# A change to a kernel

A Trainium2 kernel in raw Bass. Each change is traced through the code before it is run; then its result is given, and at the end why.

## The inputs

From the reference program:

~~~python
kernel_name = 'mk_gnn_preln_d4_gnn_r16_e0aee0'
~~~

The reference program's inputs, by name, type and shape:

~~~text
x: float32 [6250, 16]
src: int32 [206250]
dst: int32 [206250]
edge_attr_16: float32 [206250, 16]
edge_attr_6: float32 [206250, 6]
L0_gnn_W_gcn: float32 [16, 48]
L0_gnn_W1: float32 [48, 32]
L0_gnn_b1: float32 [32]
L0_gnn_W2: float32 [32, 16]
L0_gnn_b2: float32 [16]
L1_gnn_W1: float32 [6, 64]
L1_gnn_b1: float32 [64]
L1_gnn_W2: float32 [64, 256]
L1_gnn_b2: float32 [256]
L1_gnn_bias: float32 [16]
L1_gnn_gamma: float32 [16]
L1_gnn_beta: float32 [16]
L2_gnn_W1: float32 [64, 32]
L2_gnn_b1: float32 [64]
L2_gnn_W2: float32 [16, 64]
L2_gnn_b2: float32 [16]
L3_gnn_W_msg: float32 [16, 256]
L3_gnn_b_msg: float32 [256]
L3_gnn_W_attn: float32 [16, 256]
L3_gnn_b_attn: float32 [256]
~~~

## The kernel

This version passes the check below. Parts that the changes do not touch are left out, as marked.

~~~python
from contextlib import ExitStack
import concourse.bass as bass
from concourse import mybir
from concourse.alu_op_type import AluOpType as ALU
F32 = mybir.dt.float32
BF16 = mybir.dt.bfloat16
F16 = mybir.dt.float16
I32 = mybir.dt.int32
ACT = mybir.ActivationFunctionType
AX = mybir.AxisListType
P = 128
N = 6250
C = -(-N // P)
NP = C * P
E = 206250
L = -(-E // P)
D = 16
J = 26
NB = L // J
QB = 4
LQ = 440
NQ = P * LQ
NBQ = LQ // QB
# ... lines 24 to 29 stand in the diff
SKIP = 8192
SKIP_EDGE = 1 << 18
EPS = 1e-5
NC = 7
NBLK = 8
GW = 4
NPIECE = 3
GP = 3
JP = J - GP * GW
assert NB * J == L and NB % 2 == 0 and NBQ * QB == LQ and NBQ % 2 == 0 and EQ * 4 == P * L
assert P * L + 3 * (N + 1) <= 4 * NQ
class Chain:
    def __init__(self, eng, sem):
        self.eng, self.sem, self.n, self.base = eng, sem, 0, 0
    def do(self, ins):
        ins.then_inc(self.sem, 1)
        self.n += 1
        return self.n
    def wait(self, n):
        self.eng.wait_ge(self.sem, self.base + n)
    def sync(self):
        self.eng.wait_ge(self.sem, self.base + self.n)
    def to(self, ins):
        self.do(ins)
        self.sync()
    def tell(self, sem):
        self.sync()
        self.eng.sem_inc(sem, 1)
    def loop(self, i, per):
        self.start, self.per, self.base = self.n, per, i * per
    def end(self, turns):
        assert self.n - self.start == self.per, (self.n - self.start, self.per)
        self.n, self.base = self.start + turns * self.per, 0
def gnn_kernel(nc, a, out):
    ctx = ExitStack()
    def sb(name, shape, dt=F32, c=ctx):
        return c.enter_context(nc.sbuf_tensor(name, shape, dt))
    def ps(name, shape, c, dt=F32):
        return c.enter_context(nc.psum_tensor(name, shape, dt))
    def sem(name, c=ctx):
        return c.enter_context(nc.semaphore(name))
    def dram(name, shape, dt=F32):
        return nc.dram_tensor(name, shape, dt, kind="Internal").ap()
    tab = [dram(f"tab{k}", ((NP, NP, NP, 2 * NP)[k], (D, 2 * D, T2, 2 * D)[k])) for k in range(4)]
    runs = [dram(f"runs{k}", (P * L, D)) for k in range(3)]
    corr = [dram(f"corr{k}", (NP, D)) for k in range(3)]
    starts = dram("starts", (P * L, T2))
    states = dram("states", (NQ, S3))
    quad_rows = dram("quad_rows", (NQ + LQ, 4))
# ... lines 79 to 84 stand in the diff
        ones = sb("ones", [P, P])
        iota_f = sb("iota_f", [P, P])
        iota_b = sb("iota_b", [P, P], BF16)
        x = sb("x", [P, C, D])
# ... lines 89 to 91 left out
        same = sb("same", [P, L])
# ... lines 93 to 103 left out
        src_lo = sb("src_lo", [P, L])
        src_hi = sb("src_hi", [P, L])
# ... lines 106 to 119 left out
        srci = sb("srci", [P, L], I32)
# ... lines 121 to 128 left out
        def by_node(t):
            return t.rearrange("(c p) f -> p c f", p=P)
        def stage(name):
            c = ExitStack()
# ... lines 133 to 139 stand in the diff
                return sem(f"{name}_{n}")
            used.append(sem(f"{name}_{n}", sems))
            return used[-1]
        used, sems = [], ExitStack()
# ... lines 144 to 146 left out
                def _(e):
                    for s in used:
                        e.sem_clear(s)
# ... lines 150 to 156 left out
        def count(e, to, digits):
            for j in range(J):
                mm = e.matmul(to[:, 0:C], digits[:, j, 0:P], digits[:, j, P:P + C],
                              start=False, stop=False, skip_group_check=True)
            return mm
        class At:
            def __init__(self, k, i=None):
                self.k, self.i, self.b = k, i, k % 2
            def of(self, per, more):
                return self.k * per + more if self.i is None else self.i * (2 * per) + (self.k * per + more)
            def half(self, per, more):
                return self.k // 2 * per + more if self.i is None else self.i * per + (self.k // 2 * per + more)
            def cols(self, size=J, more=0):
                return bass.ds(self.of(size, more), size)
            def plus(self, d):
                return At(self.k + d, self.i)
        def walk(e, n, step, ch=None, per=0, head=0, tail=2):
# ... lines 174 to 187 left out
        c, sbl, psl, seml = stage("prep")
        with c:
# ... lines 190 to 204 left out
            digits = [sbl(f"digits{b}", [P, J, P + C], BF16) for b in range(2)]
# ... lines 206 to 211 left out
            s_in, s_zero, s_zd, s_pool, s_clear, s_v, s_mm, s_dig, s_rows = seml(
                "in", "zero", "zd", "pool", "clear", "v", "mm", "dig", "rows")
            s_diag, s_thr, s_cnt, s_cum, s_deg, s_sqrt = seml("diag", "thr", "cnt", "cum", "deg", "sqrt")
            with nc.Block() as block:
                @block.sync
                def _(e):
# ... lines 218 to 225 left out
                    part = L * T2 // 6
# ... lines 227 to 347 left out
                def _(e):
                    e.wait_ge(s_deg, 2)
                    e.activation(dinv[:, :], v1[:, :], ACT.Sqrt).then_inc(s_sqrt, 1)
# ... lines 351 to 470 left out
        def turn_wait(e, s, value):
            e.wait_ge(s, value)
            e.sem_inc(s_turns, 1)
        def indices(idx, b):
            return bass.IndirectOffsetOnAxis(ap=idx[:, b:b + 1], axis=0)
        def scan_block(e, ch, cols, msg, run, before):
            for f in range(D):
                ch.do(e.tensor_tensor_scan(run[:, :, f], same[:, cols], msg[:, :, f], before[:, J - 1, f:f + 1],
                                           ALU.mult, ALU.add))
# ... lines 480 to 492 left out
                    def _(e):
                        e.transpose(pa[0:D, 0:P], last, ident[:, :]).then_inc(s_t, 1)
                        e.wait_ge(s_sh, 1)
                        e.transpose(pb[:, 0:D], shifted[:, :], ident[0:D, 0:D]).then_inc(s_back, 1)
# ... lines 497 to 521 left out
                    def _(e):
                        e.wait_ge(s_cd, 16)
                        e.dma_start(more[:, :, :], by_node(corr[k])).then_inc(s_more, 16)
        norm_and_table(0)
        c, sbl, psl, seml = stage("gcn")
# ... lines 527 to 543 left out
                seml(f"{n}0", f"{n}1") for n in ("rows", "got", "run", "st", "kept"))
# ... lines 545 to 598 left out
                    def high_digits(at):
                        e.wait_ge(s_mm, at.of(1, 1))
                        one_hot(e, digits[at.b][:, :, P:], src_hi, at.cols(), C).then_inc(s_hi, 1)
# ... lines 602 to 697 left out
                    def step(at):
                        moved(at, GP - 1)
                        for g in range(GP):
                            low_digits(at, J * g // GP, J * (g + 1) // GP)
                            if at.k < NB - 1 and g < GP - 1:
                                moved(at.plus(1), g)
# ... lines 704 to 710 left out
        c, sbl, psl, seml = stage("gcn_nodes")
        with c:
            G = 7
# ... lines 714 to 724 left out
                def _(e):
                    for t, n in ((Wg[:, :], "L0_gnn_W_gcn"), (W1[:, :], "L0_gnn_W1"),
                                 (b1[:, :], "L0_gnn_b1"), (W2[0:32, :], "L0_gnn_W2"), (W2[32:33, :], "L0_gnn_b2")):
                        e.dma_start(t, a[n]).then_inc(s_w, 16)
# ... lines 729 to 776 left out
                def _(e):
                    e.wait_ge(s_w, 80)
                    with e.Fori(0, C // G) as i:
                        for q, (lo, hi) in enumerate(split):
                            e.wait_ge(s_u, i * 2 + (q + 1))
                            e.activation(uT[0:32, lo * P:hi * P], pu[q][0:32, 0:(hi - lo) * P], ACT.Relu,
                                         bias=b1[:, 0:1]).then_inc(s_ut, 1)
        renew_semaphores()
        norm_and_table(1)
        c, sbl, psl, seml = stage("nnconv")
# ... lines 787 to 791 left out
        JN = J - GN * GW
        NG = -(-J // 4)
        with c:
# ... lines 795 to 819 left out
            with nc.Block() as block:
# ... lines 821 to 954 left out
                    def step(at):
                        for q in range(QT):
                            rectified(at, q)
                            if q < GN:
                                moved(at, q)
# ... lines 960 to 970 left out
                def _(e):
# ... lines 972 to 1012 left out
                    def total(at, g):
                        n = min(4 * g + 4, J) - 4 * g
                        e.wait_ge(s_msg, at.of(NG, g + 3))
                        return ch.do(e.tensor_reduce(msg[at.b][:, 4 * g:4 * g + n, :], prod[g % 3][:, 0:n, :, :], AX.X, ALU.add))
                    def step(at):
                        more = at.k < NB - 1
                        e.wait_ge(s_kept[at.b], at.half(1, 1))
# ... lines 1020 to 1040 left out
        c, sbl, psl, seml = stage("bn")
        with c:
            bias, gamma, beta = (sbl(n, [P, D]) for n in ("bias", "gamma", "beta"))
            part, mean, std = (sbl(n, [P, D]) for n in ("part", "mean", "std"))
            pm, pv = psl("m"), psl("v")
            s_w, s_v, s_p, s_m, s_std = seml("w", "v", "p", "m", "std")
            def bc_n(t):
                return t[:, None, :].to_broadcast([P, C, D])
            with nc.Block() as block:
                @block.sync
                def _(e):
                    for t, n in ((bias, "bias"), (gamma, "gamma"), (beta, "beta")):
                        e.dma_start(t[:, :], a[f"L1_gnn_{n}"].to_broadcast([P, D])).then_inc(s_w, 16)
                @block.tensor
                def _(e):
                    for k, t in enumerate((pm, pv)):
                        e.wait_ge(s_p, k + 1)
                        e.matmul(t[:, 0:D], ones[:, :], part[:, :], start=True, stop=True).then_inc(s_m, 1)
                @block.scalar
                def _(e):
                    e.wait_ge(s_m, 2)
                    e.activation(std[:, :], pv[:, 0:D], ACT.Sqrt, bias=eps[:, 0:1], scale=1.0 / N).then_inc(s_std, 1)
                @block.vector
                def _(e):
# ... lines 1065 to 1068 left out
                    e.wait_ge(s_w, 48)
# ... lines 1070 to 1085 left out
                    ch.to(e.tensor_tensor(agg[:, :, :], agg[:, :, :], bc_n(beta), ALU.add))
                    ch.to(e.tensor_tensor(x[:, :, :], x[:, :, :], agg[:, :, :], ALU.add))
        renew_semaphores()
        norm_and_table(2)
# ... lines 1090 to 1103 stand in the diff
            dots = sbl("dots", [P, JH, 7])
            cc = sbl("cc", [P, JH, 2])
# ... lines 1106 to 1126 stand in the diff
            parts = ((0, NG // 2 + 1), (NG // 2 + 1, NG))
            JA = 2 * parts[0][1]
            with nc.Block() as block:
                @block.sync
# ... lines 1131 to 1198 stand in the diff
                        for j in range(2):
# ... lines 1200 to 1207 stand in the diff
                                          start=False, stop=False, skip_group_check=True)
                        mm.then_inc(s_used, 1)
                    def phase(at, part, sums=()):
                        groups = range(*parts[part])
                        steps, sums = len(groups) + 2, list(sums)
                        if part == 0:
                            turn_wait(e, s_held, at.of(1, 1))
                        n = 16 * (JA, J - JA)[part]
                        turn_wait(e, s_got[part][at.b], at.half(n, n))
                        for t in range(steps):
                            for make, g in ((turned, t), (hidden, t - 1), (vectors, t - 2)):
                                if 0 <= g < len(groups):
                                    make(at, groups[g])
                            while sums and len(sums) * steps > JH * (steps - 1 - t):
                                add(*sums.pop(0))
# ... lines 1223 to 1234 stand in the diff
                        if at.k < NB - 1:
                            phase(at.plus(1), 1, first)
                        else:
# ... lines 1238 to 1247 left out
                @block.scalar
                def _(e):
                    e.wait_ge(s_one, 1)
# ... lines 1251 to 1346 stand in the diff
                             tt(prod[:, :, 2:4, :], V[:, :, :, :], both(xs)),
                             tt(prod[:, :, 4:6, :], V[:, :, :, :], both(xd)),
                             tt(prod[:, :, 6, :], u, w)],
# ... lines 1350 to 1355 left out
                            [tt(second[:, :, 0], second[:, :, 0], cc[:, :, 1]), tt(second[:, :, 1], second[:, :, 1], cc[:, :, 0]),
                             tt(term[:, :, :, :], first[:, :, :, None].to_broadcast(two), V[:, :, :, :])],
                            [tt(m, g4[:, :, :, 0:D], term[:, :, :, :], ALU.subtract)],
# ... lines 1359 to 1412 stand in the diff
            with nc.Block() as block:
                @block.vector
                def _(e):
# ... lines 1416 to 1423 left out
        c, sbl, psl, seml = stage("quads")
        with c:
# ... lines 1426 to 1432 left out
            begun = sbl("begun", [P, LQ, 4])
# ... lines 1434 to 1442 left out
            edge_f, left = sbl("edge_f", [P, LQ]), sbl("left", [P, LQ])
# ... lines 1444 to 1446 left out
            s_v, s_zero, s_zd, s_pool, s_nq, s_cum, s_row, s_put, s_ld, s_thr, s_end, s_sh, s_back = seml(
                "v", "zero", "zd", "pool", "nq", "cum", "row", "put", "ld", "thr", "end", "sh", "back")
            with nc.Block() as block:
                @block.sync
                def _(e):
# ... lines 1452 to 1455 left out
                    e.dma_start(quad_rows[NQ:NQ + 1, :], ones[0:1, 0:4]).then_inc(s_zd, 16)
                    e.dma_start(tab[3][NP:, :].rearrange("(p c) f -> p (c f)", p=P), plain[:, :]).then_inc(s_zd, 16)
                    e.wait_ge(s_put, 16 * C)
                    e.wait_ge(s_zd, 64)
                    e.dma_start(begun[:, :, :], quad_rows[0:NQ, :].rearrange("(p l) f -> p l f", p=P)).then_inc(s_ld, 16)
# ... lines 1461 to 1463 left out
                def _(e):
                    e.iota(edge_i[:, :], pattern=[[4, LQ]], base=0, channel_multiplier=4 * LQ).then_inc(s_pool, 1)
                    e.iota(lane_i[:, :], pattern=[[0, 1]], base=0, channel_multiplier=LQ).then_inc(s_pool, 1)
                    e.wait_ge(s_zd, 32)
                    e.wait_ge(s_row, 1)
                    for q in range(C):
                        e.indirect_dma_start(out=quad_rows, out_offset=indices(first_quad, q), in_=row[:, q, :],
                                             in_offset=None, bounds_check=NQ - 1, oob_is_err=False).then_inc(s_put, 16)
                @block.tensor
                def _(e):
                    e.wait_ge(s_nq, 1)
                    e.matmul(pcum[:, 0:C], tri[:, :], nq[:, :], start=True, stop=True)
                    e.matmul(ptot[:, 0:C], ones[:, :], nq[:, :], start=True, stop=True).then_inc(s_cum, 1)
                    e.wait_ge(s_end, 1)
                    e.matmul(pthr[:, 0:P], ones[:, :], diag[:, :], start=True, stop=True)
                    e.transpose(pe[0:3, 0:P], ends[:, :], ident[:, :]).then_inc(s_thr, 1)
                    e.wait_ge(s_sh, 1)
                    e.transpose(pc[:, 0:3], shifted[:, :], ident[0:3, 0:3]).then_inc(s_back, 1)
# ... lines 1482 to 1574 left out
        c, sbl, psl, seml = stage("attn")
        CH = D * D
        E4 = 4 * QB
        with c:
# ... lines 1579 to 1587 left out
            T = [sb(f"attn_T{b}", [P, QB, 4, 2 * CH], c=banks) for b in range(2)]
# ... lines 1589 to 1638 left out
                    def step(at):
                        sources(at)
                        if at.k < NBQ - 2:
                            lines(at.plus(2))
# ... lines 1643 to 1822 left out
            G = 7
# ... lines 1824 to 1856 left out
                def _(e):
                    e.wait_ge(s_put, 16)
                    e.dma_start(more[:, :, :], by_node(merged)).then_inc(s_more, 16)
                    e.wait_ge(s_more, 16)
                @block.scalar
                def _(e):
                    e.wait_ge(s_d, 1)
                    e.activation(ea[:, :, :], ea[:, :, :], ACT.Exp).then_inc(s_ex, 1)
                    e.activation(eb[:, :, :], eb[:, :, :], ACT.Exp).then_inc(s_ex, 1)
                    e.wait_ge(s_d, 2)
                    e.activation(e1[:, :], e1[:, :], ACT.Exp).then_inc(s_ex, 1)
                    e.activation(e2[:, :], e2[:, :], ACT.Exp).then_inc(s_ex, 1)
# ... lines 1869 to 1931 left out
        c, sbl, psl, seml = stage("store")
        s_out, = seml("out")
        with nc.Block() as block:
            @block.sync
            def _(e):
                e.dma_start(out, x[:, :, :]).then_inc(s_out, 16)
                e.wait_ge(s_out, 16)
# ... lines 1939 to 1946 left out
    got = {k: np.asarray(v) for k, v in inputs.items()}
# ... lines 1948 to 1952 left out
        one = np.zeros((P * L + 4, RW), np.float32)
        one[:E, 0:D], one[:, D], one[:P * L, D + 2] = v, 1.0, src.view(np.float32)
        return np.concatenate([one[r:r + P * L].reshape(EQ, 4 * RW) for r in range(4)])
    src = np.concatenate([got["src"], np.full(pad, NP - 1, np.int32)])
# ... lines 1957 to 1980 left out
~~~

## The check

Each version is built for the chip and then run in the instruction-level simulator with its race detector on. The run must end, and the outputs must be finite and agree with the reference within bounds. A version can fail by a data race, a semaphore race, a deadlock, NaN or inf, wrong values, a read of memory that it has not written, or a refusal by the build. The simulator fills memory that was never written with NaN and refuses most reads of bytes that still belong to an earlier tile.

## Change 1, to the kernel above

~~~diff
--- before.py
+++ after.py
@@ -24,6 +24,8 @@
 EQ = P * L // 4
 RW = 32
 SKIP_QUAD = 1 << 18
+NLO = P // D
+NHI = NP // NLO
 T2 = 18
 S3 = 3 * 256
 BIG = 1e30
@@ -79,6 +81,7 @@
     merged = dram("merged", (NP, T2))
     src_key = dram("src_key", (L, P), F16)
     src_blk8 = dram("src_blk8", (L, P), F16)
+    sent_rows = dram("sent_rows", (NHI, P))
     with ctx:
         ident = sb("ident", [P, P])
         tri = sb("tri", [P, P])
@@ -133,7 +136,7 @@
             return (c, lambda n, s, dt=F32: sb(f"{name}_{n}", s, dt, c),
                     lambda n: ps(f"{name}_{n}", [P, 512], c),
                     lambda *names: [semaphore(name, n) for n in names])
-        by_indirect = {"got0", "got1", "got_a0", "got_a1", "got_b0", "got_b1", "sc0", "sc1", "cd", "g", "begin", "at",
+        by_indirect = {"got0", "got1", "got_a0", "got_a1", "got_b0", "got_b1", "sc0", "sc1", "cd", "g", "begin", "at", "got_l0", "got_l1", "got_r0", "got_r1",
                        "own", "put", "at0", "at1", "line0", "line1"}
         def semaphore(name, n):
             if n in by_indirect:
@@ -1090,14 +1093,24 @@
         c, sbl, psl, seml = stage("sheaf")
         H2 = 64
         JH = J // 2
-        NW = 4
+        NR = 4
+        PAIR = 64
+        HH = NHI // 2
         with c:
             Wz, W2 = sbl("Wz", [P, 2 * H2]), sbl("W2", [2 * H2, 2 * D])
-            b2 = sbl("b2", [1, JH, 2, D])
+            b2, b2_parts = sbl("b2", [1, JH * 2 * D]), sbl("b2_parts", [1, NPIECE, JH * 2 * D], BF16)
+            b2_rows, ones_b = sbl("b2_rows", [NPIECE, JH * 2 * D], BF16), sbl("ones_b", [NPIECE, P], BF16)
+            number_i = sbl("number_i", [P, NHI], I32)
+            number, low = sbl("number", [P, NHI], F16), sbl("low", [P, P], BF16)
+            part_i = sbl("part_i", [P, L], I32)
             idx = [sbl(f"idx{b}", [P, J], I32) for b in range(2)]
             begun = [sbl(f"begun{b}", [P, J, T2]) for b in range(2)]
-            got = [sbl(f"got{b}", [P, J, 2, T2]) for b in range(2)]
-            gT = [sbl(f"gT{q}", [P, 2 * P]) for q in range(2)]
+            begunT = [sbl(f"begunT{b}", [P, T2, J + 1]) for b in range(2)]
+            heldT = [sbl(f"heldT{b}", [P, T2, J + 1]) for b in range(2)]
+            same_h = sbl("same_h", [P, T2, J + 1])
+            same_r = sbl("same_r", [P, D, J + 1])
+            got = [sbl(f"got{b}", [P, J, PAIR]) for b in range(2)]
+            gT = [sbl(f"gT{q}", [P, P]) for q in range(2)]
             zT = [sbl(f"zT{q}", [2 * H2, 2 * P]) for q in range(2)]
             vec = [sbl(f"vec{q}", [P, JH, 2, D]) for q in range(2)]
             prod = sbl("prod", [P, JH, 7, D])
@@ -1106,21 +1119,27 @@
             first = sbl("first", [P, JH, 2])
             second = sbl("second", [P, JH, 2])
             term = sbl("term", [P, JH, 2, D])
-            msg = [sbl(f"msg{b}", [P, J, 2, D]) for b in range(2)]
-            hot_lo = [sbl(f"hot_lo{q}", [P, JH, P]) for q in range(2)]
-            hot_hi = [sbl(f"hot_hi{q}", [P, JH, C]) for q in range(2)]
-            wide = [sbl(f"wide{q}", [P, C, D]) for q in range(NW)]
+            mid = sbl("mid", [P, JH, 2, D])
+            sent = sbl("sent", [P, JH, D])
+            bits = sbl("bits", [P, NPIECE, JH, D], BF16)
+            msgT = [sbl(f"msgT{b}", [P, D, J + 1]) for b in range(2)]
+            runT = [sbl(f"runT{b}", [P, D, J + 1]) for b in range(2)]
             run = [sbl(f"run{b}", [P, J, D]) for b in range(2)]
+            lows = [sbl(f"lows{q}", [P, JH, P], BF16) for q in range(2)]
+            hot_lo = sbl("hot_lo", [P, JH, P], BF16)
+            wide = [[sbl(f"wide{b}{q}", [P, NPIECE, JH, P], BF16) for q in range(2)] for b in range(2)]
+            hot_hi = [sbl(f"hot_hi{q}", [P, NHI], BF16) for q in range(NR)]
             from_src = sbl("from_src", [P, C, D])
             banks = ExitStack()
-            pg, pz, pv, pacc = ([ps(f"sheaf_{n}{q}", [P, 512], banks) for q in range(2)] for n in ("g", "z", "v", "acc"))
-            HC = 25
-            halves = ((0, HC), (HC, C))
-            s_v, s_w, s_one, s_gT, s_gTc, s_z, s_zc, s_used, s_vc, s_vfree, s_wide, s_acc, s_sq, s_lo, s_msg, s_held = seml(
-                "v", "w", "one", "gT", "gTc", "z", "zc", "used", "vc", "vfree", "wide", "acc", "sq", "lo", "msg", "held")
-            s_idx, s_begun, s_got_a, s_got_b, s_run, s_st, s_kept = (
-                seml(f"{n}0", f"{n}1") for n in ("idx", "begun", "got_a", "got_b", "run", "st", "kept"))
-            s_got = (s_got_a, s_got_b)
+            pg, pv, pacc = ([ps(f"sheaf_{n}{q}", [P, 512], banks) for q in range(2)] for n in ("g", "v", "acc"))
+            pz = ps("sheaf_z", [P, 1024], banks)
+            s_v, s_w, s_one, s_pool, s_parts, s_gT, s_gTc, s_zc, s_used, s_vc, s_vfree, s_hot, s_acc, s_wide, s_lows = seml(
+                "v", "w", "one", "pool", "parts", "gT", "gTc", "zc", "used", "vc", "vfree", "hot", "acc", "wide", "lows")
+            s_lo, s_msg, s_idx, s_held, s_scan, s_begT, s_begT_part, s_run, s_same, s_out = seml(
+                "lo", "msg", "idx", "held", "scan", "begT", "begT_part", "run", "same", "out")
+            s_z = seml("z_even", "z_odd")
+            s_begun, s_got_l, s_got_r, s_st, s_kept = (seml(f"{n}0", f"{n}1") for n in ("begun", "got_l", "got_r", "st", "kept"))
+            s_got = (s_got_l, s_got_r)
             start_rows = starts.rearrange("(p l) f -> p l f", p=P)
             run_rows = runs[2].rearrange("(p l) f -> p l f", p=P)
             NG = JH
@@ -1131,68 +1150,66 @@
                 def _(e):
                     e.wait_ge(s_one, 1)
                     w1, w2 = a["L2_W1T"], a["L2_W2T"]
-                    s, d, one = slice(0, D), slice(T2, T2 + D), slice(D + 1, D + 2)
-                    for t, n in ((Wz[s, 0:H2], w1[0:D, :]), (Wz[d, 0:H2], w1[D:2 * D, :]),
-                                 (Wz[d, H2:], w1[0:D, :]), (Wz[s, H2:], w1[D:2 * D, :]),
-                                 (Wz[one, 0:H2], a["L2_gnn_b1"]), (Wz[one, H2:], a["L2_gnn_b1"]),
-                                 (W2[0:H2, 0:D], w2), (W2[H2:, D:], w2),
-                                 (b2.rearrange("k j t f -> k (j t) f"),
-                                  a["L2_gnn_b2"][:, None, :].to_broadcast([1, 2 * JH, D]))):
-                        e.dma_start(t, n).then_inc(s_w, 16)
-                    def load(at):
-                        e.dma_start(idx[at.b][:, :], a["src"][:, at.cols()]).then_inc(s_idx[at.b], 16)
+                    for r0 in (0, PAIR):
+                        s, d, one = slice(r0, r0 + D), slice(r0 + T2, r0 + T2 + D), slice(r0 + D + 1, r0 + D + 2)
+                        for t, n in ((Wz[s, 0:H2], w1[0:D, :]), (Wz[d, 0:H2], w1[D:2 * D, :]),
+                                     (Wz[d, H2:], w1[0:D, :]), (Wz[s, H2:], w1[D:2 * D, :]),
+                                     (Wz[one, 0:H2], a["L2_gnn_b1"]), (Wz[one, H2:], a["L2_gnn_b1"])):
+                            e.dma_start(t, n).then_inc(s_w, 16)
+                    e.dma_start(W2[0:H2, 0:D], w2).then_inc(s_w, 16)
+                    e.dma_start(W2[H2:, D:], w2).then_inc(s_w, 16)
+                    e.dma_start(b2.rearrange("k (n f) -> k n f", f=D),
+                                a["L2_gnn_b2"][:, None, :].to_broadcast([1, 2 * JH, D])).then_inc(s_w, 16)
                     def load_begun(at):
                         e.dma_start(begun[at.b][:, :, :], start_rows[:, at.cols(), :]).then_inc(s_begun[at.b], 16)
                     def step(at):
-                        e.wait_ge(s_run[at.b], at.half(1, 1))
+                        e.wait_ge(s_out, at.of(1, 1))
                         e.dma_start(run_rows[:, at.cols(), :], run[at.b][:, :, :]).then_inc(s_st[at.b], 16)
-                        if at.k < NB - 3:
-                            turn_wait(e, s_msg, at.of(1, 2))
-                            load(at.plus(3))
                         if at.k < NB - 5:
-                            turn_wait(e, s_held, at.of(1, 4))
+                            turn_wait(e, s_begT, at.of(1, 4))
                             load_begun(at.plus(5))
                         e.wait_ge(s_st[at.b], at.half(16, 16))
                         e.sem_inc(s_kept[at.b], 1)
                     for b in range(2):
                         e.sem_inc(s_kept[b], 1)
-                        load(At(b))
                         load_begun(At(b))
-                    for b in range(2):
-                        e.wait_ge(s_held, b + 1)
+                    e.wait_ge(s_parts, 1)
+                    e.dma_start(b2_rows[:, :], b2_parts.rearrange("k t n -> k (t n)").rearrange("k (t n) -> (k t) n", t=NPIECE)
+                                ).then_inc(s_w, 16)
+                    for b in range(3):
+                        e.wait_ge(s_begT, b + 1)
                         load_begun(At(b + 2))
-                    e.wait_ge(s_msg, 1)
-                    load(At(2))
-                    e.wait_ge(s_held, 3)
-                    load_begun(At(4))
                     walk(e, NB, step, head=2, tail=6)
                 @block.gpsimd
                 def _(e):
-                    with e.Fori(0, NB // 2) as i:
-                        for b in range(2):
-                            turn_wait(e, s_idx[b], i * 16 + 16)
-                            for j in range(J):
-                                e.indirect_dma_start(out=got[b][:, j, 0, :], out_offset=None, in_=tab[2],
-                                                     in_offset=indices(idx[b], j)).then_inc(s_got[int(j >= JA)][b], 16)
+                    e.iota(number_i[:, :], pattern=[[1, NHI]], base=0, channel_multiplier=0).then_inc(s_pool, 1)
+                    e.wait_ge(s_one, 1)
+                    def step(at):
+                        if at.k >= 2:
+                            turn_wait(e, s_msg, at.of(1, -1))
+                        e.tensor_copy(idx[at.b][:, :], srci[:, at.cols()]).then_inc(s_idx, 1)
+                        turn_wait(e, s_idx, at.of(1, 1))
+                        for j in range(J):
+                            e.indirect_dma_start(out=got[at.b][:, j, 0:T2], out_offset=None, in_=tab[2],
+                                                 in_offset=indices(idx[at.b], j)).then_inc(s_got[int(j >= JA)][at.b], 16)
+                    walk(e, NB, step, head=2)
                 @block.tensor
                 def _(e):
-                    e.wait_ge(s_w, 16 * 9)
-                    e.wait_ge(s_one, 1)
-                    e.sem_inc(s_z, 2)
-                    e.sem_inc(s_used, 2)
-                    e.sem_inc(s_acc, NW)
+                    e.wait_ge(s_w, 16 * 16)
+                    e.sem_inc(s_acc, NR)
                     def turned(at, g):
                         q = (at.b * NG + g) % 2
                         turn_wait(e, s_gTc, at.of(NG, g + 1))
-                        for j in range(2):
-                            mm = e.transpose(pg[q][0:2 * T2, j * P:(j + 1) * P],
-                                             got[at.b][:, 2 * g + j, :, :].rearrange("p t f -> p (t f)"), ident[:, :])
-                        mm.then_inc(s_gT, 1)
+                        e.transpose(pg[q][:, 0:P], got[at.b][:, 2 * g:2 * g + 2, :].rearrange("p t f -> p (t f)"),
+                                    ident[:, :]).then_inc(s_gT, 1)
                     def hidden(at, g):
                         q = (at.b * NG + g) % 2
                         turn_wait(e, s_gTc, at.of(NG, g + 3))
-                        turn_wait(e, s_zc, at.of(NG, g + 1))
-                        e.matmul(pz[q][:, 0:2 * P], Wz[:, :], gT[q][:, :], start=True, stop=True).then_inc(s_z, 1)
+                        turn_wait(e, s_zc, at.of(NG, g + 2))
+                        for t in range(2):
+                            rows = slice(t * PAIR, t * PAIR + 2 * T2)
+                            e.matmul(pz[:, t * 512:t * 512 + P], Wz[rows, :], gT[q][rows, :],
+                                     start=True, stop=True).then_inc(s_z[t], 1)
                     def vectors(at, g):
                         q = (at.b * NG + g) % 2
                         turn_wait(e, s_zc, at.of(NG, g + 3))
@@ -1200,8 +1217,7 @@
                             half, col = divmod(2 * g + j, JH)
                             if col == 0:
                                 turn_wait(e, s_vc, at.of(2, half + 1))
-                                e.matmul(pv[half][:, 0:JH * 2 * D], ones[0:1, :],
-                                         b2.rearrange("k j t f -> k (j t f)"), start=True, stop=False,
+                                e.matmul(pv[half][:, 0:JH * 2 * D], ones_b[:, :], b2_rows[:, :], start=True, stop=False,
                                          skip_group_check=True)
                             mm = e.matmul(pv[half][:, col * 2 * D:(col + 1) * 2 * D],
                                           zT[q][:, j * P:(j + 1) * P], W2[:, :],
@@ -1223,12 +1239,13 @@
                     def add(at, j):
                         half, col = divmod(j, JH)
                         if col == 0:
-                            turn_wait(e, s_lo, at.of(2, half + 1))
-                        turn_wait(e, s_wide, at.of(J, j + 2))
-                        for k, (lo, hi) in enumerate(halves):
-                            mm = e.matmul(pacc[k][:, 0:(hi - lo) * D], hot_lo[half][:, col, :],
-                                          wide[(at.b * J + j) % NW][:, lo:hi, :].rearrange("p c f -> p (c f)"),
-                                          start=False, stop=False, skip_group_check=True)
+                            turn_wait(e, s_wide, at.of(2, half + 1))
+                        turn_wait(e, s_hot, at.of(J, j + 1))
+                        for part in range(NPIECE):
+                            for k in range(2):
+                                mm = e.matmul(pacc[k][:, 0:HH], wide[at.b][half][:, part, col, :],
+                                              hot_hi[(at.b * J + j) % NR][:, k * HH:(k + 1) * HH],
+                                              start=False, stop=False, skip_group_check=True)
                         mm.then_inc(s_acc, 1)
                     def step(at):
                         first, second = ([(at, half * JH + j) for j in range(JH)] for half in range(2))
@@ -1251,96 +1268,137 @@
                     for s in (s_gTc, s_zc, s_vc):
                         e.sem_inc(s, 2)
                     def low_digits(at, half):
-                        def square(j):
-                            if j == 0 and at.k > 0:
-                                e.wait_ge(s_acc, at.of(J, (half + 1) * JH - J + NW))
-                            e.activation(hot_lo[half][:, j, :], iota_f[:, :], ACT.Square, scale=-1.0,
-                                         bias=src_lo[:, bass.ds(at.of(J, half * JH + j), 1)]).then_inc(s_sq, 1)
-                        def hot():
-                            e.wait_ge(s_sq, at.of(J, (half + 1) * JH))
-                            e.activation(hot_lo[half][:, :, :], hot_lo[half][:, :, :], ACT.Relu, scale=-1.0,
-                                         bias=ones[:, 0:1]).then_inc(s_lo, 1)
-                        return [lambda j=j: square(j) for j in range(JH)] + [hot]
+                        if at.k > 0:
+                            e.wait_ge(s_lo, at.of(2, half - 1))
+                        e.copy(lows[half][:, :, :],
+                               src_lo[:, bass.ds(at.of(J, half * JH), JH)][:, :, None].to_broadcast([P, JH, P])).then_inc(s_lows, 1)
                     def copy_vectors(at, half):
-                        e.wait_ge(s_used, at.of(NG, parts[half][1] + 2))
+                        e.wait_ge(s_used, at.of(NG, parts[half][1]))
                         e.wait_ge(s_vfree, at.of(2, half + 1))
                         e.copy(vec[half].rearrange("p j t f -> p (j t f)"), pv[half][:, 0:JH * 2 * D]).then_inc(s_vc, 1)
-                    def phase(at, part, digits=()):
-                        digits = list(digits)
+                    def phase(at, part, digits=None):
                         g0, g1 = parts[part]
                         for g in range(g0, g1 + 1):
                             if g < g1:
                                 q = (at.b * NG + g) % 2
                                 e.wait_ge(s_gT, at.of(NG, g + 1))
-                                e.wait_ge(s_z, at.of(NG, g + 1))
-                                e.copy(gT[q][0:2 * T2, :], pg[q][0:2 * T2, 0:2 * P]).then_inc(s_gTc, 1)
+                                if at.k > 0 or g >= 2:
+                                    for t in range(2):
+                                        e.wait_ge(s_z[t], at.of(NG, g - 1))
+                                e.copy(gT[q][:, :], pg[q][:, 0:P]).then_inc(s_gTc, 1)
                             if g > g0:
                                 q = (at.b * NG + g - 1) % 2
-                                e.wait_ge(s_z, at.of(NG, g + 2))
-                                e.wait_ge(s_used, at.of(NG, g))
-                                e.activation(zT[q][:, :], pz[q][:, 0:2 * P], ACT.Relu).then_inc(s_zc, 1)
-                            for make in digits[:2]:
-                                make()
-                            del digits[:2]
+                                for t in range(2):
+                                    e.wait_ge(s_z[t], at.of(NG, g))
+                                if at.k > 0 or g >= 3:
+                                    e.wait_ge(s_used, at.of(NG, g - 2))
+                                e.activation(zT[q].rearrange("p (t n) -> p t n", t=2),
+                                             pz.rearrange("p (t n) -> p t n", t=2)[:, :, 0:P], ACT.Relu).then_inc(s_zc, 1)
+                            if digits and g == g0:
+                                low_digits(*digits)
                         copy_vectors(at, part)
-                        for make in digits:
-                            make()
+                    def begins(at):
+                        e.wait_ge(s_begun[at.b], at.half(16, 16))
+                        if at.k > 0:
+                            e.wait_ge(s_scan, at.of(1, 0))
+                            e.copy(begunT[at.b][:, :, 0], heldT[1 - at.b][:, :, J]).then_inc(s_begT_part, 1)
+                        e.copy(same_h[:, :, 1:], same[:, None, at.cols()].to_broadcast([P, T2, J])).then_inc(s_begT_part, 1)
+                        e.copy(begunT[at.b][:, :, 1:], begun[at.b].rearrange("p j f -> p f j")).then_inc(s_begT, 1)
+                    def held(at):
+                        e.wait_ge(s_scan, at.of(1, 1))
+                        e.copy(got[at.b][:, :, T2:2 * T2], heldT[at.b][:, :, 1:].rearrange("p f j -> p j f")).then_inc(s_held, 1)
+                    def runs_of(at):
+                        if at.k > 0:
+                            e.wait_ge(s_run, at.of(1, 0))
+                        e.copy(same_r[:, :, 1:], same[:, None, at.cols()].to_broadcast([P, D, J])).then_inc(s_same, 1)
+                    def put_out(at):
+                        e.wait_ge(s_run, at.of(1, 1))
+                        e.wait_ge(s_kept[at.b], at.half(1, 1))
+                        e.copy(run[at.b][:, :, :], runT[at.b][:, :, 1:].rearrange("p f j -> p j f")).then_inc(s_out, 1)
                     def step(at):
                         if at.k < NB - 1:
-                            phase(at.plus(1), 1, low_digits(at, 1))
-                            if at.k < NB - 2:
-                                phase(at.plus(2), 0, low_digits(at.plus(1), 0))
-                            else:
-                                for make in low_digits(at.plus(1), 0):
-                                    make()
-                        else:
-                            for make in low_digits(at, 1):
-                                make()
-                    phase(At(0), 0)
-                    phase(At(0), 1)
-                    phase(At(1), 0, low_digits(At(0), 0))
-                    walk(e, NB, step, head=2)
+                            phase(at.plus(1), 1, (at.plus(1), 1))
+                        if at.k < NB - 2:
+                            held(at.plus(2))
+                            if at.k < NB - 3:
+                                begins(at.plus(3))
+                            phase(at.plus(2), 0, (at.plus(2), 0))
+                        put_out(at)
+                        if at.k < NB - 1:
+                            runs_of(at.plus(1))
+                    for k in range(2):
+                        begins(At(k))
+                        held(At(k))
+                    begins(At(2))
+                    runs_of(At(0))
+                    phase(At(0), 0, (At(0), 0))
+                    phase(At(0), 1, (At(0), 1))
+                    phase(At(1), 0, (At(1), 0))
+                    walk(e, NB, step, head=2, tail=4)
                 @block.vector
                 def _(e):
                     ch = Chain(e, s_v)
-                    ch.do(e.memset(Wz[:, :], 0.0))
-                    ch.do(e.memset(W2[:, :], 0.0))
-                    for t in gT + pacc:
+                    for t in (Wz, W2, pacc[0], pacc[1]):
                         ch.do(e.memset(t[:, :], 0.0))
-                    ch.do(e.memset(run[1][:, J - 1, :], 0.0))
-                    ch.do(e.memset(got[1][:, J - 1, 1, :], 0.0))
+                    ch.do(e.memset(ones_b[:, :], 1.0))
+                    for t in got + [same_h, same_r]:
+                        ch.do(e.memset(t[:, :, :], 0.0))
+                    ch.do(e.memset(runT[1][:, :, J], 0.0))
+                    ch.do(e.memset(begunT[0][:, :, 0], 0.0))
+                    ch.do(e.tensor_scalar(part_i[:, :], srci[:, :], NLO - 1, None, ALU.bitwise_and))
+                    ch.sync()
+                    ch.do(e.tensor_copy(src_lo[:, :], part_i[:, :]))
+                    ch.sync()
+                    ch.do(e.tensor_scalar(part_i[:, :], srci[:, :], NLO.bit_length() - 1, None, ALU.arith_shift_right))
+                    ch.sync()
+                    ch.do(e.tensor_copy(src_hi[:, :], part_i[:, :]))
+                    e.wait_ge(s_pool, 1)
+                    ch.do(e.tensor_copy(number[:, :], number_i[:, :]))
+                    ch.sync()
+                    ch.to(e.tensor_scalar(number_i[:, 0:P], number_i[:, 0:P], D.bit_length() - 1, None, ALU.arith_shift_right))
+                    ch.do(e.tensor_copy(low[:, :], number_i[:, 0:P]))
                     ch.sync()
                     e.sem_inc(s_one, 1)
                     e.sem_inc(s_vfree, 2)
-                    e.sem_inc(s_wide, 1)
+                    e.wait_ge(s_w, 16 * 15)
+                    for part in range(NPIECE):
+                        ch.to(e.tensor_copy(b2_parts[:, part, :], b2[:, :]))
+                        if part < NPIECE - 1:
+                            ch.to(e.tensor_tensor(b2[:, :], b2[:, :], b2_parts[:, part, :], ALU.subtract))
+                    e.sem_inc(s_parts, 1)
                     two = [P, JH, 2, D]
+                    def rows(t):
+                        return t.rearrange("p f j -> p (f j)")
                     def hold(at):
-                        e.wait_ge(s_begun[at.b], at.half(16, 16))
-                        for f in range(T2):
-                            ch.do(e.tensor_tensor_scan(got[at.b][:, :, 1, f], same[:, at.cols()], begun[at.b][:, :, f],
-                                                       got[1 - at.b][:, J - 1, 1, f:f + 1], ALU.mult, ALU.add))
-                        ch.tell(s_held)
-                    def high_digits(at, half):
-                        hi = src_hi[:, bass.ds(at.of(J, half * JH), JH)]
-                        ch.do(e.tensor_tensor(hot_hi[half][:, :, :], iota_f[:, None, 0:C].to_broadcast([P, JH, C]),
-                                              hi[:, :, None].to_broadcast([P, JH, C]), ALU.is_equal))
-                    def widen(at, j):
-                        half, col = divmod(j, JH)
+                        e.wait_ge(s_begT, at.of(1, 1))
+                        e.wait_ge(s_begT_part, at.of(2, 1))
+                        if at.k >= 2:
+                            e.wait_ge(s_held, at.of(1, -1))
+                        ch.do(e.tensor_tensor_scan(rows(heldT[at.b]), rows(same_h), rows(begunT[at.b]), 0.0, ALU.mult, ALU.add))
+                        ch.tell(s_scan)
+                    def sums(at):
+                        e.wait_ge(s_same, at.of(1, 1))
+                        if at.k >= 2:
+                            e.wait_ge(s_out, at.of(1, -1))
+                        ch.to(e.tensor_copy(msgT[at.b][:, :, 0], runT[1 - at.b][:, :, J]))
+                        ch.do(e.tensor_tensor_scan(rows(runT[at.b]), rows(same_r), rows(msgT[at.b]), 0.0, ALU.mult, ALU.add))
+                        ch.tell(s_run)
+                    def choose(at, j):
                         e.wait_ge(s_acc, at.of(J, j + 1))
-                        e.tensor_tensor(wide[(at.b * J + j) % NW][:, :, :],
-                                        msg[at.b][:, j, 1, :][:, None, :].to_broadcast([P, C, D]),
-                                        hot_hi[half][:, col, :][:, :, None].to_broadcast([P, C, D]),
-                                        ALU.mult).then_inc(s_wide, 1)
+                        e.tensor_scalar(hot_hi[(at.b * J + j) % NR][:, :], number[:, :], src_hi[:, bass.ds(at.of(J, j), 1)], None,
+                                        ALU.is_equal).then_inc(s_hot, 1)
                     def messages(at, half):
-                        g4 = got[at.b][:, half * JH:(half + 1) * JH, :, :]
+                        g4 = got[at.b][:, half * JH:(half + 1) * JH, 0:2 * T2].rearrange("p j (t f) -> p j t f", t=2)
                         xs, xd = g4[:, :, 0, 0:D], g4[:, :, 1, 0:D]
                         V = vec[half]
                         u, w = V[:, :, 0, :], V[:, :, 1, :]
-                        m = msg[at.b][:, half * JH:(half + 1) * JH, :, :]
+                        m = mid[:, :, :, :]
                         def both(t):
                             return t[:, :, None, :].to_broadcast(two)
                         def tt(out, in0, in1, op=ALU.mult):
                             return lambda: e.tensor_tensor(out, in0, in1, op)
+                        def by_lane(t):
+                            return g4[:, :, t, D:D + 1].to_broadcast([P, JH, D])
                         uw = dots[:, :, 6]
                         return [
                             [tt(prod[:, :, 0:2, :], V[:, :, :, :], V[:, :, :, :]),
@@ -1359,54 +1417,96 @@
                             [tt(term[:, :, 0, :], second[:, :, 0][:, :, None].to_broadcast([P, JH, D]), w),
                              tt(term[:, :, 1, :], second[:, :, 1][:, :, None].to_broadcast([P, JH, D]), u)],
                             [tt(m, m, term[:, :, :, :], ALU.subtract)],
-                            [tt(m, m, g4[:, :, :, D:D + 1].to_broadcast(two))],
+                            [tt(sent[:, :, :], mid[:, :, 1, :], by_lane(1)),
+                             tt(msgT[at.b][:, :, 1 + half * JH:1 + (half + 1) * JH].rearrange("p f j -> p j f"),
+                                mid[:, :, 0, :], by_lane(0))],
                         ]
-                    def half_step(at, half, widened=True):
+                    def widened(at, half):
+                        def hot():
+                            e.wait_ge(s_lows, at.of(2, half + 1))
+                            return e.tensor_tensor(hot_lo[:, :, :], lows[half][:, :, :],
+                                                   low[:, None, :].to_broadcast([P, JH, P]), ALU.is_equal)
+                        def copied(part):
+                            return lambda: e.tensor_copy(bits[:, part, :, :], sent[:, :, :])
+                        def left(part):
+                            out = bits[:, part + 1, :, :] if part == NPIECE - 2 else sent[:, :, :]
+                            return lambda: e.tensor_tensor(out, sent[:, :, :], bits[:, part, :, :], ALU.subtract)
+                        def spread(part):
+                            return lambda: e.tensor_tensor(
+                                wide[at.b][half][:, part, :, :].rearrange("p j (t f) -> p j t f", t=NLO),
+                                bits[:, part, :, None, :].to_broadcast([P, JH, NLO, D]),
+                                hot_lo.rearrange("p j (t f) -> p j t f", t=NLO), ALU.mult)
+                        return [[copied(0), hot], [left(0)], [copied(1)], [left(1)], [spread(0), spread(1), spread(2)]]
+                    def half_step(at, half, chosen=True):
                         nxt = at.plus(1)
-                        cols = list(range(half * JH, (half + 1) * JH)) if widened else []
+                        cols = list(range(half * JH, (half + 1) * JH)) if chosen else []
                         if at.k < NB - 1:
                             n = 16 * (JA, J - JA)[half]
                             e.wait_ge(s_got[half][nxt.b], nxt.half(n, n))
                             if cols:
-                                widen(at, cols.pop(0))
+                                choose(at, cols.pop(0))
                             e.wait_ge(s_vc, nxt.of(2, half + 3))
-                            for level in messages(nxt, half):
+                            levels = messages(nxt, half)
+                            n_msg = len(levels)
+                            for k, level in enumerate(levels + widened(nxt, half)):
+                                if k == n_msg + 4 and nxt.k >= 2:
+                                    e.wait_ge(s_acc, at.of(J, (half + 1) * JH - J + NR))
                                 for make in level:
                                     n = ch.do(make())
-                                if cols:
-                                    widen(at, cols.pop(0))
+                                if cols and k % 4 != 3:
+                                    choose(at, cols.pop(0))
                                 ch.wait(n)
-                            e.sem_inc(s_vfree, 1)
-                            if half == 1:
-                                e.sem_inc(s_msg, 1)
+                                if k == n_msg - 1:
+                                    e.sem_inc(s_vfree, 1)
+                                    if half == 1:
+                                        e.sem_inc(s_msg, 1)
+                                if k == n_msg:
+                                    e.sem_inc(s_lo, 1)
+                            e.sem_inc(s_wide, 1)
                         for j in cols:
-                            widen(at, j)
+                            choose(at, j)
                     def step(at):
-                        if at.k > 0:
-                            e.wait_ge(s_wide, at.of(J, 1))
-                        high_digits(at, 1)
                         half_step(at, 0)
-                        e.wait_ge(s_kept[at.b], at.half(1, 1))
-                        scan_block(e, ch, at.cols(), msg[at.b][:, :, 0, :], run[at.b], run[1 - at.b])
-                        ch.tell(s_run[at.b])
-                        if at.k < NB - 1:
-                            e.wait_ge(s_wide, at.of(J, JH + 1))
-                            high_digits(at.plus(1), 0)
+                        sums(at)
                         half_step(at, 1)
                         if at.k < NB - 3:
                             hold(at.plus(3))
                     for b in range(2):
                         hold(At(b))
-                    high_digits(At(0), 0)
                     for half in range(2):
-                        half_step(At(-1), half, widened=False)
+                        half_step(At(-1), half, chosen=False)
                     hold(At(2))
-                    walk(e, NB, step, ch, 2 * 19 + 2 + D + T2, head=2, tail=4)
-                    e.wait_ge(s_acc, NB * J + NW)
-                    for k, (lo, hi) in enumerate(halves):
-                        ch.do(e.tensor_copy(from_src[:, lo:hi, :],
-                                            pacc[k][:, 0:(hi - lo) * D].rearrange("p (c f) -> p c f", f=D)))
-                    ch.sync()
+                    walk(e, NB, step, ch, 2 * 28 + 3, head=2, tail=4)
+                    e.wait_ge(s_acc, NB * J + NR)
+                    e.wait_ge(s_out, NB)
+            turn = sbl("turn", [P, NHI])
+            back = sbl("back", [NHI // 7, 7, P])
+            s_u, s_t, s_sent, s_from = seml("u", "t", "sent", "from")
+            n7 = NHI // 7
+            with nc.Block() as block:
+                @block.vector
+                def _(e):
+                    ch = Chain(e, s_u)
+                    for k in range(2):
+                        ch.do(e.tensor_copy(turn[:, k * HH:(k + 1) * HH], pacc[k][:, 0:HH]))
+                    ch.sync()
+                    e.wait_ge(s_t, 1)
+                    ch.do(e.tensor_copy(back[:, 0:4, :].rearrange("p t n -> p (t n)"), pg[0][0:n7, :]))
+                    ch.to(e.tensor_copy(back[:, 4:7, :].rearrange("p t n -> p (t n)"), pg[1][0:n7, 0:3 * P]))
+                    e.sem_inc(s_sent, 1)
+                @block.tensor
+                def _(e):
+                    e.wait_ge(s_u, 2)
+                    for t in range(7):
+                        mm = e.transpose(pg[t // 4][0:n7, t % 4 * P:(t % 4 + 1) * P], turn[:, t * n7:(t + 1) * n7], ident[:, :])
+                    mm.then_inc(s_t, 1)
+                @block.sync
+                def _(e):
+                    e.wait_ge(s_sent, 1)
+                    e.dma_start(sent_rows.rearrange("(t h) n -> h t n", t=7), back[:, :, :]).then_inc(s_from, 16)
+                    e.wait_ge(s_from, 16)
+                    e.dma_start(from_src[:, :, :], by_node(sent_rows.rearrange("h (t f) -> (h t) f", f=D))).then_inc(s_from, 16)
+                    e.wait_ge(s_from, 32)
             banks.close()
             node_sums(2, run[1][:, J - 1, :])
             s_n, = seml("n")
~~~

### Trace

**Step 1, the hunks in order.**
- Constants: NLO = 8, NHI = 6272/8 = 784. DRAM `sent_rows` is [784, 128]. `by_indirect` gains the four `got_l/got_r` names.
- Stage buffers: `got` [P,26,64], transposed scan buffers with J+1 = 27 columns, `wide` as four bf16 [P,3,13,128], `hot_hi` as four [P,784]. PSUM: pg, pv, pacc (2 each) plus `pz` [P,1024].
- sync: 15 weight DMAs plus `b2_rows`; loads of `begun` only.
- gpsimd: `iota`, `idx` copied from `srci`, gathers.
- tensor: one transpose per group, two K=36 matmuls, 6 matmuls per added column.
- scalar: `lows`, `begins`, `held`, `runs_of`, `put_out`.
- vector: two scans per block (`hold` and `sums`), three-piece split, `choose`; chain count 59.
- New block: `turn`, transposes, `back`, `sent_rows`, `from_src`.

**Step 2, space.** PSUM is six 2 KiB banks plus 4 KiB for `pz`, exactly 8 banks. `pz[:, 0:128]` and `pz[:, 512:640]` lie in different banks. In SBUF, the replaced buffers held about 48.8 KB; the new ones about 109.3 KB (`wide` 39936, `got` 13312), plus `turn` 3136 and `back` 3584. Growth is about 67 KB. The kept locals add about 25 KB, so the stage is near 140 KB. The global list is partly left out, so no total can be formed. The printed large globals are 6448 B each.

**Step 3, bias load.** DMAs before `s_parts` number 2*6 + 2 + 1 = 15, matching `16 * 15`; `b2_rows` makes 16, matching tensor's wait. Is the source form legal? `b2_parts` is one partition of 1248 elements; the view `(k t) n` gives dim 0 a step of 416 with count 3. The Trainium skill says a DMA takes its partition from dim 0. This step is not a whole row, so on silicon the addressing is doubtful. All offsets (0, 416, 832) stay inside the one-partition tensor under flat reading, which gives the intended pieces. No printed line decides how it is lowered; it remains a risk. The three bf16 pieces times ones restore b2.

**Step 4, index arithmetic.** `srci & 7` goes to `src_lo`, `srci >> 3` to `src_hi`, with `ch.sync()` between each write of `part_i` and its reader. `number` reaches 783, exact in F16. `low` = i >> 4, so row p = lo*16+f, matching `(t f)` with t=8. Whether `srci` still holds the source, and whether later stages need the old digits, lies in left-out lines.

**Step 5, held scan.** Column 0 of `same_h` is 0, so each f restarts from `begunT[...,0]`. That is memset for block 0 and copied from `heldT[1-b][:,:,J]` otherwise. Parts: block 0 gives 1, later blocks 2, total 2k+1 = `at.of(2, 1)`. Could `begins(k)` overwrite `same_h` under scan k-1? It waits `s_scan >= k`. Could scan k overwrite `heldT` still being read? `s_held >= k-1` covers `held(k-2)`, and the parts wait covers the carry copy of k-1.

**Step 6, begun loads.** The prologue loads 0, 1, then 2, 3, 4 after `s_begT` 1, 2, 3. Step k waits k+4, so `begins(k+3)` has finished with the same slot before load k+5. The last load is at k=56, block 61.

**Step 7, got.** gpsimd at k waits `s_msg >= k-1`, so `messages(k-2)` are done, hence also its transposes through `s_vc`. May `held(k+2)` overwrite got of block k? It needs `s_scan >= k+3`; scan k+2 follows `messages(k)` on vector: ordered. Columns 36:64 are zeroed before `s_one`, so the full transpose reads written bytes. The same `s_msg` wait protects `idx`, since the messages waited for the gathers. The gather counts are 224 and 192 per turn.

**Step 8, PE pipeline.** Let n = 13k+g. `turned` needs `s_gTc >= n+1` with 2 given: copy n-2 done. `hidden` needs `s_zc >= n+2`: relu n-1 done, which the single `pz` requires. Relu waits both `s_z[t] >= n+1` for its own n. The two matmuls are on row tiles 0 and 64, but each has its own bank and semaphore. Gap check for a cycle: relu of t-2 precedes PE's `hidden(t-1)`, and needs `vectors(t-4)`, issued two turns earlier. Scalar copies group t-1 before relu t-2, and that transpose is already issued. `copy_vectors(at,0)` waits 7 groups, covering columns 0..13; part 1 waits 13.

**Step 9, lows and wide.** `lows[half]` of k waits `s_lo >= 2k+half-1`, the previous use of that half. `hot` waits 2k+half+1. `wide` for nxt=k+1 waits s_acc 26k+13(half+1)-26+4; less NR=4, all adds of block k-1 in that half are finished. `choose` waits 26k+j+1, freeing slot j-4. PE's add waits `s_wide` 2k+half+1 and `s_hot` 26k+j+1.

Middle trip k=10: vector half 0 reads vectors (11,0), copied by scalar in step 9. PE runs phase (11,1) with adds (10,0..12), whose wide was made in step 9. Scalar (12,0) needs `s_lo >= 23`, supplied by vector half 0. No cycle follows. At k=61 only `choose`, `sums`, adds and `put_out` remain on vector, PE and scalar.

**Step 10, run scan.** `same_r[:,:,0]` is 0 and `msgT[:,:,0]` takes the previous run. `sums(k)` waits `s_out >= k-1`, freeing `runT[b]`; `runs_of(k+1)` waits `s_run >= k+1`. Output `run[b]` waits `s_kept`, with one token given initially.

**Step 11, counts and values.** Messages gain one instruction: 20; the split adds 2+1+1+1+3 = 8; that makes 28 per half. `sums` 2 and `hold` 1 give 59, so `end` agrees. Three bf16 pieces keep fp32 precision. pacc is memset over all 512 columns, so start=False gives the right sum with bits set or clear.

**Step 12, final transpose.** `turn` slices of 112 columns become [112,128]; pg holds four in one bank and three in the other. `s_u >= 2`, `s_t`, and `s_sent` order them. `(t h) n` places hi = 112t+h, and `(h t) f` gives node 8*hi+lo. The second DMA waits `s_from >= 16` before reading DRAM, and 32 ends it.

**Step 13, weighing.** No printed ordering fault appears. The riskiest new access is the shared `pz`, closed by `turn_wait(e, s_zc, at.of(NG, g + 2))`. Residual risk lies in the `b2_parts` view, space, and unseen uses of `srci`, `src_lo` and `src_hi`. The forecast is a pass, with a build refusal as the next likeliest outcome.

Verdict before the run: it passes the check (chance of passing: 71 in 100).

### Result

The version was refused by the build.

~~~text
AssertionError: Cannot rearrange SBTensorHandle or PSumTensorHandle across different partitions
  line 2077, in kernel: gnn_kernel(nc, a, out)
  line 1149, in gnn_kernel: @block.sync
  line 1177, in _: e.dma_start(b2_rows[:, :], b2_parts.rearrange("k t n -> k (t n)").rearrange("k (t n) -> (k t) n", t=NPIECE)
~~~

## Trying a fix

Step 3 flagged this view as a risk without settling it; the build now refuses it. The message's line 1177 regroups `(k t) n`, turning `b2_parts`' one partition into `NPIECE` = 3. Repair: use three single-row DMAs, each within one partition; `s_w` then ends at 18 * 16 = 288.

~~~diff
--- before.py
+++ after.py
@@ -1175,6 +1175,6 @@
                         load_begun(At(b))
                     e.wait_ge(s_parts, 1)
-                    e.dma_start(b2_rows[:, :], b2_parts.rearrange("k t n -> k (t n)").rearrange("k (t n) -> (k t) n", t=NPIECE)
-                                ).then_inc(s_w, 16)
+                    for part in range(NPIECE):
+                        e.dma_start(b2_rows[part:part + 1, :], b2_parts[:, part, :]).then_inc(s_w, 16)
                     for b in range(3):
                         e.wait_ge(s_begT, b + 1)
@@ -1196,5 +1196,5 @@
                 @block.tensor
                 def _(e):
-                    e.wait_ge(s_w, 16 * 16)
+                    e.wait_ge(s_w, 16 * (15 + NPIECE))
                     e.sem_inc(s_acc, NR)
                     def turned(at, g):
~~~

Each source slice and its destination row is [1, 416], so no partition is regrouped. The vector wait for 15 DMAs still precedes `s_parts` and therefore the three new increments; tensor waits for all 18. The other printed SBUF and PSUM rearranges keep their leading axis. Risk remains in what the build refusal hid: the SBUF total, the 1024-column `pz`, and left-out uses of the changed digits. A pass is somewhat more likely than not. Chance of passing: 73 in 100.

The patched version was refused by the build.

~~~text
AssertionError: ran out of SBUF while allocating tensor sums2_more (dt.float32[128, 49, 16]); need 3136B, have 928B (base=228416, top=229344)
  line 1511, in gnn_kernel: node_sums(2, run[1][:, J - 1, :])
  line 490, in node_sums: more = sbl("more", [P, C, D])
  line 136, in <lambda>: return (c, lambda n, s, dt=F32: sb(f"{name}_{n}", s, dt, c),
  line 68, in sb: return c.enter_context(nc.sbuf_tensor(name, shape, dt))
~~~

### A second try, on top of the first

The first fault is gone: the build passes the bias load, and a fault that it hid now shows. At line 1511 `node_sums(2, ...)` asks for `sums2_more`, 49 * 16 * 4 = 3136 bytes per partition, while 229344 - 228416 = 928 remain. The change's larger stage is still open there. `banks.close()` frees only PSUM, although `turn` (784 * 4 = 3136) and `back` (7 * 128 * 4 = 3584) are finished, as is `part_i` (1612 * 4 = 6448), used only in the vector prologue. A repair has to release at least 2208 bytes before the call, and likely some for left-out allocations. Placing these three in `banks`, as `attn_T` is placed, releases 13168 bytes. `run` and `from_src` must stay, and stay below the freed tiles.

~~~diff
--- before.py
+++ after.py
@@ -1103,5 +1103,4 @@
             number_i = sbl("number_i", [P, NHI], I32)
             number, low = sbl("number", [P, NHI], F16), sbl("low", [P, P], BF16)
-            part_i = sbl("part_i", [P, L], I32)
             idx = [sbl(f"idx{b}", [P, J], I32) for b in range(2)]
             begun = [sbl(f"begun{b}", [P, J, T2]) for b in range(2)]
@@ -1134,4 +1133,5 @@
             pg, pv, pacc = ([ps(f"sheaf_{n}{q}", [P, 512], banks) for q in range(2)] for n in ("g", "v", "acc"))
             pz = ps("sheaf_z", [P, 1024], banks)
+            part_i = sb("sheaf_part_i", [P, L], I32, banks)
             s_v, s_w, s_one, s_pool, s_parts, s_gT, s_gTc, s_zc, s_used, s_vc, s_vfree, s_hot, s_acc, s_wide, s_lows = seml(
                 "v", "w", "one", "pool", "parts", "gT", "gTc", "zc", "used", "vc", "vfree", "hot", "acc", "wide", "lows")
@@ -1480,6 +1480,6 @@
                     e.wait_ge(s_acc, NB * J + NR)
                     e.wait_ge(s_out, NB)
-            turn = sbl("turn", [P, NHI])
-            back = sbl("back", [NHI // 7, 7, P])
+            turn = sb("sheaf_turn", [P, NHI], c=banks)
+            back = sb("sheaf_back", [NHI // 7, 7, P], c=banks)
             s_u, s_t, s_sent, s_from = seml("u", "t", "sent", "from")
             n7 = NHI // 7
~~~

With the three tiles released by `banks.close()`, 928 + 13168 = 14096 bytes stand free, and 10960 remain after `sums2_more`. The peak inside the stage is unchanged, and it already fitted. Both blocks that use the tiles have ended before the close, and the second waits for its last DMA. The remaining risk is larger left-out allocations in `node_sums` and the simulator's first run over the new pipeline, which the two refusals have hidden so far. Chance of passing: 79 in 100.

The patched version passed the check.

The run confirms both repairs together: the three single-row DMAs with the wait for 18, and the release of `turn`, `back` and `part_i` before `node_sums`. The patch cures both faults and gives up no part of the change. Whether `part_i` had to move was not tested alone; that choice allowed for left-out allocations in `node_sums`. The patched version passed in the simulator and was not run on a chip.

## Why change 1 failed

The rule for the first refusal comes from the message: a view of an `SBTensorHandle` or `PSumTensorHandle` may not regroup across partitions. The Trainium skill's page on SBUF agrees in substance, in its rule for compute engines: an operand's partitions come from dim 0 alone, and it must step exactly one row. Before the change, `b2.rearrange("k j t f -> k (j t) f")` merged free dimensions only.

The second rule is about space: a buffer keeps its bytes until the `ExitStack` that holds it closes. A helper called inside `with c:`, such as `node_sums`, therefore has to fit on top of everything still held by `c`. Before the change `turn`, `back` and `part_i` did not exist, and the trace puts the growth of the stage near 67 KB.

On a chip. The build refuses this version, so no program exists and nothing reaches a chip.

The trace in hindsight. Step 3 went wrong. It found the exact view, said that its step "is not a whole row", and then left it as a doubt: "No printed line decides how it is lowered; it remains a risk." The rule that it had just cited takes the partition from dim 0, and a tensor of one partition has no three partitions to give. The shape `[1, NPIECE, JH * 2 * D]` and the pattern `(k t) n` were enough to count the view as a fault; that the build refuses it is known from the message. Step 13 repeated the error by ranking the shared `pz` as the riskiest new access and the view as residual.

Step 2 rightly formed no total, since part of the global list is left out. It weighed only the stage, though, and not the call to `node_sums` on top of it, which is where the space ran out once the view was mended. The allocations of `node_sums` and part of the global list stand in left-out lines, so the trace could have named this shortage as a risk but could not have counted it. The patched version shows that the new pipeline passes the check.

To carry over. When a change in raw Bass spreads data from one SBUF partition over several, check every `rearrange` on the on-chip tensor: a view of an `SBTensorHandle` or `PSumTensorHandle` that moves a free dimension into dim 0, as `"k (t n) -> (k t) n"` does, is refused by the build even if all its offsets lie inside the tensor. When a stage grows, also count the space of what is called while it is still open.
